# A change to a kernel

A Trainium2 kernel in Tile for eight cores. Each change is traced through the code before it is run; then its result is given, and at the end why.

## The inputs

From the reference program:

~~~python
kernel_name = 'mk_xattn_ffn_d1_seqx_r4_ef2cb3'
~~~

The reference program's inputs, by name, type and shape, before any split over the cores:

~~~text
x: bfloat16 [16, 256, 512]
fside_S2_0: bfloat16 [256]
ctx_2048: bfloat16 [16, 256, 512]
L0_xattn_k: bfloat16 [32, 512]
L0_ffn_gate_w: bfloat16 [64, 512]
L0_ffn_gate_up_proj: bfloat16 [64, 512, 384]
L0_ffn_down_proj: bfloat16 [64, 192, 512]
L0_ffn_shared_gate_w: bfloat16 [384, 512]
L0_ffn_shared_up_w: bfloat16 [384, 512]
L0_ffn_shared_down_w: bfloat16 [512, 384]
~~~

## The kernel

This version passes the check below. Parts that the changes do not touch are left out, as marked.

~~~python
import concourse.bass as bass
from concourse import mybir
from concourse.libnrt import PhysicalAddress, get_dma_mask_from_physical, logical_to_physical_core_id
from concourse.masks import make_identity
F16 = mybir.dt.float16
BF = mybir.dt.bfloat16
F32 = mybir.dt.float32
I32 = mybir.dt.int32
U32 = mybir.dt.uint32
ALU = mybir.AluOpType
ACT = mybir.ActivationFunctionType
AX = mybir.AxisListType
MESH = ("core_a", "core_b", "hbm")
NB, NH, NI, L, P = 16, 4, 8, 512, 128
NL = 11
NE = NB - NL
PL, PE_ = 8 * NL, 16 * NE
W = 520
EPS = 1e-5
def input_shard_spec():
    return {
        "x": (None, MESH, None),
        "ctx_2048": (None, MESH, None),
        "fside_S2_0": (MESH,),
        "L0_xattn_k": (MESH, None),
        "L0_ffn_gate_up_proj": (MESH, None, None),
        "L0_ffn_down_proj": (MESH, None, None),
    }
def kernel(tc, ins, outs):
# ... lines 30 to 33 left out
    gw_d = ins["L0_ffn_gate_w"]
    gu_d, dn_d = ins["L0_ffn_gate_up_proj"], ins["L0_ffn_down_proj"]
    sg_d, su_d, sd_d = ins["L0_ffn_shared_gate_w"], ins["L0_ffn_shared_up_w"], ins["L0_ffn_shared_down_w"]
    kp = nc.dram_tensor("kpad", [NH, 640], BF)
    agd = nc.dram_tensor("agd", [8, NH, P, L], F16)
    snd = nc.dram_tensor("snd", [2048 + 1024, W], BF)
    x2d = nc.dram_tensor("x2d", [NH * P, L], BF)
    dense = nc.dram_tensor("dense", [4096 + 1024, L], BF)
    from contextlib import ExitStack
    def rev(ap):
        return ap[:, ::-1]
    with ExitStack() as es:
        cst = es.enter_context(tc.sbuf_pool(name="cst", bufs=1))
        wk = es.enter_context(tc.sbuf_pool(name="wk", bufs=2))
        ps = es.enter_context(tc.psum_pool(name="ps", bufs=1))
        st1 = es.enter_context(ExitStack())
        yp = st1.enter_context(tc.sbuf_pool(name="yp", bufs=1))
        def pst(shape, dt, tag, bufs):
            return ps.tile(shape, dt, name=tag, tag=tag, bufs=bufs)
        zk = cst.tile([NH, 128], BF, name="zk")
        nc.vector.memset(zk[:], 0.0)
        wz = cst.tile([P, L], F16, name="wz")
        nc.vector.memset(wz[:], 0.0)
        x_sb = cst.tile([P, NH, L], BF, name="x_sb", tag="rc0")
        c_sb = cst.tile([P, NH, L], BF, name="c_sb", tag="rc1")
        T = cst.tile([P, NH, L], BF, name="T", tag="rc2")
        kap = kp[:, :]
        skb = cst.tile([P, 32], BF, name="skb")
        gw = yp.tile([64, L], BF, name="gw")
        sgw = yp.tile([P, 3, L], BF, name="sgw")
        suw = yp.tile([P, 3, L], BF, name="suw")
        sdw = cst.tile([P, 4, 384], BF, name="sdw")
        wgA = [cst.tile([P, 4, 4, 2, P], BF, name="wgA%d" % q) for q in range(2)]
        wgB = [cst.tile([P, 4, 4, 2, 64], BF, name="wgB%d" % q) for q in range(2)]
        wdn = cst.tile([P, 8, 2, L], BF, name="wdn")
        zt = yp.tile([P, 4, W], BF, name="zt")
        def load_xc(h):
            nc.sync.dma_start(out=x_sb[:, h, :], in_=x_d[:, h * NI:(h + 1) * NI, :].rearrange("b i l -> i b l"))
            nc.sync.dma_start(out=c_sb[:, h, :], in_=c_d[:, h * NI:(h + 1) * NI, :].rearrange("b i l -> i b l"))
        with tc.manual_schedule(engines={mybir.EngineType.SP, mybir.EngineType.Activation}):
            nc.scalar.dma_start(out=kp[:, 128:640], in_=k_d[:, :])
            warm = cst.tile([NH, 1], F32, name="warm")
            nc.scalar.activation(out=warm[:], in_=zk[:, 0:1], func=ACT.Exp)
            nc.sync.dma_start(out=x_sb[:, 0, :], in_=x_d[:, 0:NI, :].rearrange("b i l -> i b l"))
            nc.scalar.dma_start(out=kp[:, 0:128], in_=zk[:])
            nc.sync.dma_start(out=c_sb[:, 0, :], in_=c_d[:, 0:NI, :].rearrange("b i l -> i b l"))
            nc.sync.dma_start(out=skb[:], in_=sk_d[:].unsqueeze(0).to_broadcast([P, 32]))
            for h in range(NH):
                (nc.sync if h else nc.scalar).dma_start(out=T[:, h, :], in_=bass.AP(kap.tensor, 1 + 640 * h, [[1, P], [1, L]]))
                if h + 1 < NH:
                    load_xc(h + 1)
            nc.sync.dma_start(out=gw[:], in_=gw_d[:, :])
            nc.sync.dma_start(out=sgw[:], in_=sg_d[:, :].rearrange("(a p) f -> p a f", p=P))
            nc.sync.dma_start(out=suw[:], in_=su_d[:, :].rearrange("(a p) f -> p a f", p=P))
            nc.sync.dma_start(out=sdw[:], in_=sd_d[:, :].rearrange("(a p) f -> p a f", p=P))
            for e in range(8):
                gue = gu_d[e].rearrange("(p a) (k c) -> p (a k) c", a=4, k=2)
                nc.sync.dma_start(out=wgA[e // 4][:, e % 4].rearrange("p a k c -> p (a k) c"), in_=gue[:, :, 0:P])
                nc.sync.dma_start(out=wgB[e // 4][:, e % 4].rearrange("p a k c -> p (a k) c"), in_=gue[:, :, P:192])
            nc.sync.dma_start(out=wdn[:, :, 0, :], in_=dn_d[:, 0:P, :].rearrange("e p l -> p e l"))
            nc.sync.dma_start(out=wdn[64:P, :, 1, :], in_=dn_d[:, P:192, :].rearrange("e p l -> p e l"))
        idh = cst.tile([P, P], F16, name="idh")
        idb = cst.tile([P, P], BF, name="idb")
        E = cst.tile([P, NB], F16, name="E")
        Sel = cst.tile([P, 8 * 144], F16, name="Sel")
        Mi = cst.tile([P, NI], F32, name="Mi")
        skm = cst.tile([P, NH, NI], F32, name="skm")
        skp = cst.tile([P, NH], F32, name="skp")
        Bo = cst.tile([P, NH, P], F16, name="Bo")
        U = cst.tile([P, P], F16, name="U")
        Ui = cst.tile([P, P], F16, name="Ui")
        io_t = cst.tile([P, 32], F32, name="io_t")
        io_p = cst.tile([P, 1], F32, name="io_p")
        io_1 = cst.tile([P, P, 4], BF, name="io_1")
        th = cst.tile([P, 4], F32, name="th")
        io_e = cst.tile([P, P, 8], F16, name="io_e")
        dump = cst.tile([P, 8], F32, name="dump")
        pi = cst.tile([P, 1], I32, name="pi")
        pr = cst.tile([P, 2], I32, name="pr")
        prf = cst.tile([P, 2], F32, name="prf")
        E8 = cst.tile([P, 8], F32, name="E8")
        R8 = cst.tile([P, P], F16, name="R8")
        rs2 = cst.tile([P, 4, 8], F16, name="rs2")
        rst = cst.tile([P, 8, 32], F16, name="rst")
        RH = cst.tile([P, 8, 68], F16, name="RH")
        mhalf = cst.tile([P, 1], F32, name="mhalf")
        ones = cst.tile([P, 1], F32, name="ones")
        gwT = cst.tile([P, 4, 64], BF, name="gwT")
        eb = cst.tile([P, 8, W], BF, name="eb")
        xe = cst.tile([PE_, 2, L], BF, name="xe")
        xq = cst.tile([PL, 4, L], BF, name="xq")
        fe = cst.tile([PE_, 2, L], BF, name="fe")
        falle = cst.tile([PE_, 2, 8, L], BF, name="falle")
        def keep_warm(n):
            hot = pst([P, L], F32, "sm", 1)
            for _ in range(n):
                nc.tensor.matmul(hot[:], lhsT=wz[:, 0:P], rhs=wz[:], start=True, stop=True)
        def const_0():
            nc.gpsimd.memset(mhalf[:], -0.5)
            nc.gpsimd.memset(ones[:], 1.0)
            nc.gpsimd.memset(idh[:], 0.0)
            nc.gpsimd.affine_select(out=idh[:], in_=idh[:], pattern=[[-1, P]], compare_op=ALU.not_equal, fill=1.0, base=0, channel_multiplier=1)
            nc.vector.memset(Sel[:], 0.0)
        def const_1():
            with nc.allow_low_precision(reason="0/1 entries"):
                nc.vector.tensor_reduce(out=E[:], in_=idh[:].rearrange("p (i b) -> p b i", b=NB), axis=AX.X, op=ALU.add)
            nc.vector.tensor_copy(Sel[:].rearrange("p (j x) -> p j x", x=144)[:, :, 0:NB], E[:].unsqueeze(1).to_broadcast([P, NI, NB]))
            nc.vector.tensor_copy(idb[:], idh[:])
        def const_2():
            nc.vector.tensor_reduce(out=Mi[:], in_=idh[:].rearrange("p (i b) -> p i b", b=NB), axis=AX.X, op=ALU.add)
            nc.vector.tensor_tensor(out=skm[:], in0=skb[:].rearrange("p (h i) -> p h i", i=NI), in1=Mi[:].unsqueeze(1).to_broadcast([P, NH, NI]), op=ALU.mult)
            nc.vector.tensor_reduce(out=skp[:], in_=skm[:], axis=AX.X, op=ALU.add)
        def const_Bo(h):
            nc.gpsimd.tensor_scalar(out=Bo[:, h, :].rearrange("p (j b) -> p j b", b=NB), in0=E[:].unsqueeze(1).to_broadcast([P, NI, NB]), scalar1=skp[:, h:h + 1], scalar2=None, op0=ALU.mult)
        def const_3():
            tg = pst([P, 4, 64], BF, "sm", 1)
            for f in range(4):
                nc.tensor.transpose(tg[:, f, :], gw[:, f * P:(f + 1) * P], idb[0:64, 0:64])
            nc.scalar.copy(gwT[:], tg[:])
        def const_4():
            nc.gpsimd.memset(zt[:], 0.0)
            nc.gpsimd.memset(eb[:, :, L:W], 0.0)
            for q in range(4):
                nc.sync.dma_start(out=snd[q * 512:(q + 1) * 512, :].rearrange("(p a) f -> p a f", a=4), in_=zt[:])
        def const_5():
            nc.gpsimd.memset(U[:], 1.0)
            nc.gpsimd.affine_select(out=U[:], in_=U[:], pattern=[[1, P]], compare_op=ALU.is_gt, fill=0.0, base=0, channel_multiplier=-1)
            nc.gpsimd.memset(Ui[:], 1.0)
            nc.gpsimd.affine_select(out=Ui[:], in_=Ui[:], pattern=[[1, P]], compare_op=ALU.is_ge, fill=0.0, base=0, channel_multiplier=-1)
            nc.gpsimd.iota(io_e[:], pattern=[[1, P], [0, 8]], base=0, channel_multiplier=0, allow_small_or_imprecise_dtypes=True)
            nc.gpsimd.iota(io_t[:], pattern=[[1, 32]], base=0, channel_multiplier=0, allow_small_or_imprecise_dtypes=True)
            nc.gpsimd.iota(io_p[:], pattern=[[1, 1]], base=0, channel_multiplier=1, allow_small_or_imprecise_dtypes=True)
            nc.gpsimd.iota(th[:], pattern=[[1, 4]], base=0, channel_multiplier=0, allow_small_or_imprecise_dtypes=True)
            nc.gpsimd.iota(io_1[:], pattern=[[1, P], [0, 4]], base=1, channel_multiplier=0, allow_small_or_imprecise_dtypes=True)
            nc.gpsimd.iota(dump[:], pattern=[[128, 8]], base=2048, channel_multiplier=1, allow_small_or_imprecise_dtypes=True)
            nc.gpsimd.iota(pi[:], pattern=[[1, 1]], base=0, channel_multiplier=1)
        def const_6():
            nc.gpsimd.memset(rs2[:], 1.0)
            nc.gpsimd.memset(rs2[:, :, 0:1], 0.0)
            nc.gpsimd.memset(rst[:], 1.0)
            nc.gpsimd.memset(rst[:, :, 0:1], 0.0)
            nc.gpsimd.memset(RH[:, :, 35:36], 1.0)
            nc.vector.tensor_scalar(out=pr[:, 0:1], in0=pi[:], scalar1=7, scalar2=9, op0=ALU.bitwise_and, op1=ALU.logical_shift_left)
            nc.vector.tensor_scalar(out=pr[:, 1:2], in0=pi[:], scalar1=3, scalar2=None, op0=ALU.logical_shift_right)
            nc.vector.tensor_reduce(out=E8[:], in_=idh[:].rearrange("p (b r) -> p r b", r=8), axis=AX.X, op=ALU.add)
            nc.vector.tensor_tensor(out=R8[:].rearrange("p (b r) -> p b r", r=8), in0=U[:].rearrange("p (b r) -> p b r", r=8), in1=E8[:].unsqueeze(1).to_broadcast([P, 16, 8]), op=ALU.mult)
            nc.vector.tensor_copy(prf[:], pr[:])
            nc.vector.tensor_copy(RH[:, :, 33:35], prf[:].unsqueeze(1).to_broadcast([P, 8, 2]))
        WT_g = cst.tile([P, 4, 384], BF, name="WT_g")
        WT_u = cst.tile([P, 4, 384], BF, name="WT_u")
        WT_d = cst.tile([P, 3, L], BF, name="WT_d")
        def weight_T(blocks):
            t = pst([P, 8, P], BF, "y", 2)
            q = 0
            for src, dst, n, a in blocks:
                for f in range(n):
                    nc.tensor.transpose(t[:, q + f, :], src[:, a, f * P:(f + 1) * P], idb[:])
                q += n
            q = 0
            for src, dst, n, a in blocks:
                nc.scalar.copy(dst[:, :, a * P:(a + 1) * P], t[:, q:q + n, :])
                q += n
        xnT = cst.tile([P, 4, NH, P], F16, name="xnT", tag="rc3")
        x2b = yp.tile([P, NH, L], BF, name="x2b")
        S = cst.tile([64, NB, NH, NI], BF, name="S")
        RT = cst.tile([P, 8, 32], BF, name="RT")
        rs_x = cst.tile([P, NH], F32, name="rs_x")
        mv_x = cst.tile([P, NH, 2], F32, name="mv_x")
        hq = cst.tile([P, 3, 4, PL], F16, name="hq")
        he = cst.tile([P, 3, 2, PE_], F16, name="he")
        vs, crs, ws, vcT, css, accs, xns, lgs, mxs, nms, exs, sms, rss, mvs, wts = ({} for _ in range(15))
        kvs, ys, yes, ycs = {}, {}, {}, {}
        def stats_x(h):
            st = wk.tile([P, 6], F32, name="stx")
            nc.vector.bn_stats(out=st[:], in_=x_sb[:, h, :])
            nc.vector.bn_aggr(out=mv_x[:, h, :], in_=st[:])
            nc.vector.tensor_scalar(out=rs_x[:, h:h + 1], in0=mv_x[:, h, 1:2], scalar1=EPS, scalar2=None, op0=ALU.add)
            nc.gpsimd.tensor_tensor(out=rs_x[:, h:h + 1], in0=rs_x[:, h:h + 1], in1=mhalf[:], op=ALU.pow)
        def prep(h):
            crs[h] = wk.tile([P, L], F16, name="cr")
            nc.gpsimd.tensor_copy(crs[h][:], c_sb[:, h, ::-1])
            vs[h] = wk.tile([P, L], F16, name="v")
            nc.vector.tensor_scalar(out=vs[h][:], in0=x_sb[:, h, ::-1], scalar1=mv_x[:, h, 0:1], scalar2=rs_x[:, h:h + 1], op0=ALU.subtract, op1=ALU.mult)
        def prep_w(h):
            ws[h] = wk.tile([P, L], F16, name="w_")
            nc.gpsimd.tensor_tensor(out=ws[h][:], in0=vs[h][:], in1=crs[h][:], op=ALU.mult)
        def prep_T(h):
            t = pst([P, 8, P], F16, "tp", 1)
            for m in range(4):
                nc.tensor.transpose(t[:, m, :], vs[h][:, (3 - m) * P:(4 - m) * P], idh[:])
            for m in range(4):
                nc.tensor.transpose(t[:, 4 + m, :], crs[h][:, (3 - m) * P:(4 - m) * P], idh[:])
            vcT[h] = wk.tile([P, 8, P], F16, name="vcT")
            nc.scalar.copy(vcT[h][:], t[:])
        def kv(s):
            h, g = divmod(s, 4)
            kvs[s] = yp.tile([P, 4, 2, P], F16, name="KV", bufs=4)
            for jj in range(2):
                j = g * 2 + jj
                va = vcT[h][:, 0:4, :].rearrange("p m (i b) -> p m i b", b=NB)
                ca = vcT[h][:, 4:8, j * 16:(j + 1) * 16].unsqueeze(2).to_broadcast([P, 4, NI, NB])
                nc.vector.tensor_tensor(out=kvs[s][:, :, jj, :].rearrange("p m (i b) -> p m i b", b=NB), in0=va, in1=ca, op=ALU.mult)
        def Y(s):
            h, g = divmod(s, 4)
            y = ys[s] = pst([P, 2, L], F32, "y", 2)
            for jj in range(2):
                for m in range(4):
                    nc.tensor.matmul(y[:, jj, m * P:], lhsT=kvs[s][:, m, jj, :], rhs=T[:, h, 0:L - m * P], start=(m == 0), stop=(m == 3), skip_group_check=True)
        def YE(s):
            yes[s] = yp.tile([P, 2, L], F16, name="ye", bufs=3)
            nc.scalar.copy(yes[s][:], ys[s][:])
        def YC(s):
            h, g = divmod(s, 4)
            ycs[s] = yp.tile([P, 2, L], F16, name="yc", bufs=3)
            nc.vector.tensor_tensor(out=ycs[s][:], in0=yes[s][:], in1=c_sb[:, h, :].unsqueeze(1).to_broadcast([P, 2, L]), op=ALU.mult)
        def SL(s):
            h, g = divmod(s, 4)
            if g == 0:
                accs[h] = pst([P, L], F32, "acc", 2)
                nc.tensor.matmul(accs[h][:], lhsT=idb[:], rhs=x_sb[:, h, :], start=True, stop=False)
            if g == 3:
                nc.tensor.matmul(accs[h][:], lhsT=idh[:], rhs=css[h][:], start=False, stop=False)
            for jj in range(2):
                j = g * 2 + jj
                nc.tensor.matmul(accs[h][:], lhsT=Sel[:, j * P:(j + 1) * P], rhs=ycs[s][:, jj, :], start=False, stop=(j == 7))
        def SP(h):
            sp_ = pst([P, L], F32, "sm", 1)
            nc.tensor.matmul(sp_[:], lhsT=Bo[:, h, :], rhs=ws[h][:], start=True, stop=True)
            lgs["sp"] = sp_
        def CS(h):
            css[h] = wk.tile([P, L], F16, name="cs")
            nc.vector.tensor_tensor(out=css[h][:], in0=lgs["sp"][:, ::-1], in1=c_sb[:, h, :], op=ALU.mult)
        def ln_a(h):
            st = wk.tile([P, 6], F32, name="bst")
            mvs[h] = wk.tile([P, 2], F32, name="bmv")
            rss[h] = wk.tile([P, 1], F32, name="brs")
            nc.vector.bn_stats(out=st[:], in_=accs[h][:])
            nc.vector.bn_aggr(out=mvs[h][:], in_=st[:])
            nc.vector.tensor_scalar(out=rss[h][:], in0=mvs[h][:, 1:2], scalar1=EPS, scalar2=None, op0=ALU.add)
            nc.gpsimd.tensor_tensor(out=rss[h][:], in0=rss[h][:], in1=mhalf[:], op=ALU.pow)
        n_ag = [0]
        def ln_b(h, cc):
            nb = wk.tile([P, 1], F32, name="nb")
            nc.vector.scalar_tensor_tensor(out=nb[:], in0=mvs[h][:, 0:1], scalar=-1.0, in1=rss[h][:], op0=ALU.mult, op1=ALU.mult)
            xns[h] = wk.tile([P, L], F16, name="xn")
            nc.scalar.activation(out=xns[h][:], in_=accs[h][:], func=ACT.Identity, bias=nb[:], scale=rss[h][:])
            n_ag[0] += cc.remote_dma_broadcast_einops(agd[:, h, :, :], xns[h][:], remote_sem=sem_ag, repeat="R p l -> S R p l")
            nc.scalar.copy(x2b[:, h, :], accs[h][:])
            nc.sync.dma_start(out=x2d[h * P:(h + 1) * P, :], in_=x2b[:, h, :])
        def g_T(h):
            t3 = pst([P, 4, P], F16, "tp", 1)
            for m in range(4):
                nc.tensor.transpose(t3[:, m, :], xns[h][:, m * P:(m + 1) * P], idh[:])
            nc.scalar.copy(xnT[:, :, h, :], t3[:])
        def g_lg(h):
            lg = lgs[h] = pst([P, 64], F32, "sm", 1)
            for f in range(4):
                nc.tensor.matmul(lg[:], lhsT=xnT[:, f, h, :], rhs=gwT[:, f, :], start=(f == 0), stop=(f == 3))
            mxs[h] = wk.tile([P, 8], F32, name="mx")
            nc.vector.max(out=mxs[h][:], in_=lg[:])
            nms[h] = wk.tile([P, 1], F32, name="nm")
            nc.vector.tensor_scalar(out=nms[h][:], in0=mxs[h][:, 0:1], scalar1=-1.0, scalar2=None, op0=ALU.mult)
        def g_ex(h):
            exs[h] = wk.tile([P, 64], F32, name="ex")
            sms[h] = wk.tile([P, 1], F32, name="smx")
            nc.scalar.activation(out=exs[h][:], in_=lgs[h][:], func=ACT.Exp, bias=nms[h][:], scale=1.0, accum_out=sms[h][:])
        def g_wt(h):
            rc = wk.tile([P, 1], F32, name="rc")
            nc.vector.reciprocal(rc[:], sms[h][:])
            nc.vector.tensor_scalar(out=exs[h][:], in0=exs[h][:], scalar1=rc[:], scalar2=1e-30, op0=ALU.mult, op1=ALU.max)
            wts[h] = wk.tile([P, 64], BF, name="wt")
            nc.vector.scalar_tensor_tensor(out=wts[h][:], in0=lgs[h][:], scalar=mxs[h][:, 5:6], in1=exs[h][:], op0=ALU.is_ge, op1=ALU.mult)
        def g_S(h):
            t4 = pst([64, P], BF, "sm", 1)
            nc.tensor.transpose(t4[:], wts[h][:], idb[:])
            nc.vector.tensor_copy(S[:, :, h, :].rearrange("e b j -> e j b"), t4[:].rearrange("e (j b) -> e j b", b=NB))
        def sh_mm(dst, W, a, lo, hi):
            for f in range(4):
                nc.tensor.matmul(dst[:, lo:hi], lhsT=W[:, f, a * P:(a + 1) * P], rhs=xnT[:, f].rearrange("p h t -> p (h t)")[:, lo:hi], start=(f == 0), stop=(f == 3))
        with tc.collective(replica_groups=G8, shared_outs=[agd[:], RT[:]], sems=2) as cc:
            sem_ag, sem_rt = cc.sems
            with tc.manual_schedule(engines={mybir.EngineType.PE, mybir.EngineType.DVE, mybir.EngineType.Activation, mybir.EngineType.Pool}):
# ... lines 316 to 327 left out
                for s in range(16):
# ... lines 329 to 360 left out
                    elif g == 2:
# ... lines 362 to 371 left out
                        if h >= 2:
                            g_S(h - 2)
                    else:
                        YC(s - 1)
                        if s + 2 < 16:
# ... lines 377 to 394 left out
                g_wt(2)
                weight_T([(suw, WT_u, 4, 0), (suw, WT_u, 4, 1)])
                g_S(2)
                ln_b(3, cc)
                gu_p = pst([P, 2, L], F32, "y", 2)
                sh_mm(gu_p[:, 0, :], WT_g, 0, 0, 384)
                g_T(3)
                sh_mm(gu_p[:, 1, :], WT_u, 0, 0, 256)
                g_lg(3)
                g_ex(3)
                g_wt(3)
                weight_T([(sgw, WT_g, 4, 2), (suw, WT_u, 4, 2)])
                g_S(3)
            for w in range(2):
                nc.sync.dma_start(out=xe[:, w, :], in_=x2d[:, :].rearrange("(w t b) l -> w t b l", w=2, b=NB)[w][:, NL:NB])
            for q in range(4):
                nc.sync.dma_start(out=xq[:, q, :], in_=x2d[:, :].rearrange("(m q b) l -> q m b l", q=4, b=NB)[q][:, 0:NL])
            n_rt = cc.remote_dma_broadcast_einops(RT[:], S[:].rearrange("e b h j -> e b (h j)"), remote_sem=sem_rt,
                                                  rearrange="R (S a) b t -> S (b R) a t")
            cc.wait_inc(sem_rt, n_rt, acquire=[RT[:]])
            cc.wait_inc(sem_ag, n_ag[0], acquire=[agd[:]])
        M = cst.tile([P, 8, 32], F16, name="M")
        C = cst.tile([P, 8, 32], F16, name="C")
        ge = cst.tile([P, 2, P, 8], F16, name="ge")
        be = cst.tile([P, 2, 8], F16, name="be")
        RHn = cst.tile([P, 8, 68], F16, name="RHn")
        Gs = cst.tile([P, 8, 4], F32, name="Gs")
        r0 = cst.tile([P, 8], F32, name="r0")
        cm = cst.tile([P, 8, 32], F32, name="cm")
        eq = cst.tile([P, 8, 32], F32, name="eq")
        u_ = cst.tile([P, 8], F32, name="u_")
        row = cst.tile([P, 8], F32, name="row")
        gi = cst.tile([P, 8], I32, name="gi")
        sr = cst.tile([P, 8], F32, name="sr")
        si = cst.tile([P, 8], I32, name="si")
        ww = cst.tile([P, 8], F32, name="ww")
        gx = cst.tile([P, 8, L], F16, name="gx")
        K = cst.tile([P, 8, 32], F16, name="K")
        cnt = cst.tile([P, 4, 8], F16, name="cnt")
        ci = cst.tile([P, 4, 8], F16, name="ci")
        RB = cst.tile([P, 2, 8, 4], F16, name="RB")
        bf_ = cst.tile([P, 8, 32], F16, name="bf_")
        D4 = cst.tile([P, 8, 4], F32, name="D4")
        uq = cst.tile([P, 8], F32, name="uq")
        bd = cst.tile([P, 8, 31], F16, name="bd")
        ui = cst.tile([P, 8], I32, name="ui")
        Bs = cst.tile([P, 8, 4], F32, name="Bs")
        g4 = cst.tile([P, 8, 4], F32, name="g4")
        hp_ = cst.tile([P, 8], F32, name="hp_")
        cv = cst.tile([P, 8], F32, name="cv")
        pos = cst.tile([P, 8], F32, name="pos")
        okv = cst.tile([P, 8], F32, name="okv")
        ov = cst.tile([P, 8], BF, name="ov")
        ovs = cst.tile([P, 8, 8], BF, name="ovs")
        ovn = cst.tile([P, 1], F32, name="ovn")
        ovi = cst.tile([1, 1], I32, name="ovi")
        giu, siu = gi[:].bitcast(U32), si[:].bitcast(U32)
        agf = agd[:].rearrange("r h p l -> (r h p) l")
        HV = (slice(0, 4), slice(4, 8))
        def early(ap):
            return ap.rearrange("p (m q b) -> p m q b", q=4, b=NB)[:, :, :, 0:NL]
        def late(ap):
            return ap.rearrange("p (t b) -> p t b", b=NB)[:, :, NL:NB]
        def by_q(ap):
            return ap.rearrange("p q (m b) -> p m q b", b=NL)
        def by_w(ap):
            return ap.rearrange("p w (t b) -> p (w t) b", b=NE)
        def sh_act(a, gu_p):
            sg = wk.tile([P, 512], F16, name="sg")
            nc.scalar.activation(out=sg[:], in_=gu_p[:, 0, :], func=ACT.Silu)
            nc.vector.tensor_tensor(out=by_q(hq[:, a]), in0=early(gu_p[:, 1, :]), in1=early(sg[:]), op=ALU.mult)
            nc.vector.tensor_tensor(out=by_w(he[:, a]), in0=late(gu_p[:, 1, :]), in1=late(sg[:]), op=ALU.mult)
        with tc.manual_schedule(engines={mybir.EngineType.PE, mybir.EngineType.DVE, mybir.EngineType.Activation, mybir.EngineType.Pool}):
            sh_mm(gu_p[:, 0, :], WT_g, 0, 384, 512)
            sh_mm(gu_p[:, 1, :], WT_u, 0, 256, 512)
            nc.vector.tensor_scalar(out=M[:], in0=RT[:], scalar1=0.0, scalar2=None, op0=ALU.is_gt)
            nc.vector.tensor_tensor_scan(out=C[:].rearrange("p e t -> p (e t)"), data0=rst[:].rearrange("p e t -> p (e t)"), data1=M[:].rearrange("p e t -> p (e t)"), initial=0.0, op0=ALU.mult, op1=ALU.add)
            sh_act(0, gu_p)
            nc.scalar.copy(RH[:, :, 36:68], RT[:])
            nc.scalar.copy(RH[:, :, 0:32], C[:])
            gu1 = pst([P, 2, L], F32, "y", 2)
            sh_mm(gu1[:, 0, :], WT_g, 1, 0, 512)
            sh_mm(gu1[:, 1, :], WT_u, 1, 0, 512)
            bp = pst([P, 2, 8], F32, "sm", 1)
            nc.tensor.matmul(bp[:, 0, :], lhsT=U[:], rhs=C[:, :, 31], start=True, stop=True)
            nc.tensor.matmul(bp[:, 1, :], lhsT=Ui[:], rhs=C[:, :, 31], start=True, stop=True)
            nc.vector.tensor_scalar(out=be[:], in0=bp[:], scalar1=255.0, scalar2=None, op0=ALU.min)
            nc.vector.tensor_copy(RH[:, :, 32], be[:, 0, :])
            nc.scalar.mul(RHn[:], RH[:], -1.0)
            for w in range(2):
                nc.vector.tensor_tensor(out=ge[:, w], in0=io_e[:], in1=be[:, w, :].unsqueeze(1).to_broadcast([P, P, 8]), op=ALU.is_ge)
            gu2 = pst([P, 2, L], F32, "y", 2)
            sh_mm(gu2[:, 0, :], WT_g, 2, 0, 512)
            sh_act(1, gu1)
            Gp = []
# ... lines 490 to 495 left out
            def each(f):
                for q in range(2):
                    f(q, HV[q])
# ... lines 499 to 521 left out
            def bucket_1():
                nc.vector.tensor_tensor(out=K[:], in0=C[:], in1=be[:, 0, :].unsqueeze(2).to_broadcast([P, 8, 32]), op=ALU.add)
                nc.vector.scalar_tensor_tensor(out=K[:], in0=K[:], scalar=128.0, in1=M[:], op0=ALU.is_le, op1=ALU.mult)
                with nc.allow_low_precision(reason="counts up to 8"):
                    nc.vector.tensor_reduce(out=cnt[:].rearrange("p q e -> p e q"), in_=K[:].rearrange("p e (m q) -> p e q m", q=4), axis=AX.X, op=ALU.add)
                nc.vector.tensor_tensor_scan(out=ci[:].rearrange("p q e -> p (q e)"), data0=rs2[:].rearrange("p q e -> p (q e)"), data1=cnt[:].rearrange("p q e -> p (q e)"), initial=0.0, op0=ALU.mult, op1=ALU.add)
            def bucket_2():
                rp = pst([P, NH], F32, "acc", 2)
                nc.tensor.matmul(rp[:], lhsT=R8[:], rhs=ci[:, :, 7], start=True, stop=True)
                nc.vector.tensor_tensor(out=ci[:], in0=ci[:], in1=cnt[:], op=ALU.subtract)
                nc.vector.tensor_tensor(out=RB[:, 0], in0=ci[:].rearrange("p q e -> p e q"), in1=rp[:].unsqueeze(1).to_broadcast([P, 8, NH]), op=ALU.add)
                nc.vector.tensor_scalar(out=RB[:, 1], in0=RB[:, 0], scalar1=-1.0, scalar2=None, op0=ALU.mult)
            def bucket_3():
                Bp = pst([P, 8, NH], F32, "acc", 2)
                for e in range(8):
                    for w in range(2):
                        nc.tensor.matmul(Bp[:, e, :], lhsT=ge[:, w, :, e], rhs=RB[:, w, e, :], start=(w == 0), stop=(w == 1))
                nc.vector.tensor_tensor(out=bd[:], in0=bf_[:, :, 1:32], in1=bf_[:, :, 0:31], op=ALU.subtract)
                nc.vector.tensor_tensor(out=bf_[:, :, 1:32], in0=bd[:], in1=cm[:, :, 1:32], op=ALU.mult)
                nc.vector.tensor_tensor(out=bf_[:, :, 0], in0=bf_[:, :, 0], in1=cm[:, :, 0], op=ALU.mult)
                nc.vector.tensor_copy(ui[:], u_[:])
                nc.vector.tensor_scalar(out=ui[:], in0=ui[:], scalar1=3, scalar2=None, op0=ALU.bitwise_and)
                nc.vector.tensor_copy(uq[:], ui[:])
                nc.vector.tensor_reduce(out=D4[:], in_=bf_[:].rearrange("p e (m q) -> p e q m", q=4), axis=AX.X, op=ALU.add)
                nc.vector.tensor_tensor(out=g4[:], in0=uq[:].unsqueeze(2).to_broadcast([P, 8, NH]), in1=th[:].unsqueeze(1).to_broadcast([P, 8, NH]), op=ALU.is_equal)
                nc.vector.tensor_tensor(out=row[:], in0=row[:], in1=Gs[:, :, 2], op=ALU.add)
                nc.vector.tensor_tensor(out=D4[:], in0=Bp[:], in1=D4[:], op=ALU.add)
            def bucket_4():
                nc.vector.tensor_tensor(out=cv[:], in0=u_[:], in1=uq[:], op=ALU.subtract)
                nc.vector.tensor_tensor(out=Bs[:], in0=D4[:], in1=g4[:], op=ALU.mult)
                nc.vector.scalar_tensor_tensor(out=cv[:], in0=cv[:], scalar=NL / 4.0, in1=Gs[:, :, 2], op0=ALU.mult, op1=ALU.add)
                nc.vector.tensor_reduce(out=pos[:], in_=Bs[:], axis=AX.X, op=ALU.add)
                nc.vector.tensor_scalar(out=eb[:, :, L], in0=cv[:], scalar1=1.0, scalar2=None, op0=ALU.add)
                nc.vector.scalar_tensor_tensor(out=hp_[:], in0=Gs[:, :, 2], scalar=NL - 0.5, in1=Gs[:, :, 3], op0=ALU.is_le, op1=ALU.mult)
                nc.vector.scalar_tensor_tensor(out=okv[:], in0=pos[:], scalar=63.5, in1=hp_[:], op0=ALU.is_le, op1=ALU.mult)
                nc.vector.scalar_tensor_tensor(out=sr[:], in0=Gs[:, :, 1], scalar=0.125, in1=pos[:], op0=ALU.mult, op1=ALU.add)
                nc.vector.scalar_tensor_tensor(out=sr[:], in0=uq[:], scalar=512.0, in1=sr[:], op0=ALU.mult, op1=ALU.add)
                nc.vector.tensor_tensor(out=sr[:], in0=sr[:], in1=dump[:], op=ALU.subtract)
                nc.vector.tensor_tensor(out=sr[:], in0=sr[:], in1=okv[:], op=ALU.mult)
                nc.vector.tensor_tensor(out=si[:], in0=sr[:], in1=dump[:], op=ALU.add)
                nc.vector.tensor_tensor(out=ov[:], in0=Gs[:, :, 3], in1=okv[:], op=ALU.subtract)
            gxTs, gys, hds, scat = {}, {}, {}, []
            sls = [cst.tile([P, 2, P], F16, name="sl%d" % q) for q in range(2)]
            for q in range(2):
                nc.gpsimd.memset(sls[q][:], 0.0)
            def x_T(e):
                t = pst([P, 4, P], F16, "sm" if e % 2 else "tp", 1)
                for f in range(4):
                    nc.tensor.transpose(t[:, f, :], gx[:, e, :].rearrange("s (p a) -> s a p", a=4)[:, f, :], idh[:])
                gxTs[e] = wk.tile([P, 4, P], F16, name="gxT")
                nc.vector.tensor_copy(gxTs[e][:], t[:])
            def x_gu(e):
                gy = pst([P, 2, L], F32, "y", 2)
                gu = gy[:, 0, 0:384].rearrange("p (a t) -> p a t", a=3)
                for a in range(3):
                    for f in range(4):
                        w = wgA[e // 4][:, e % 4, f, a, :] if a < 2 else wgB[e // 4][:, e % 4, f].rearrange("p k c -> p (k c)")
                        nc.tensor.matmul(gu[:, a, :], lhsT=w, rhs=gxTs[e][:, f, :], start=(f == 0), stop=(f == 3))
                sl = sls[e % 2]
                nc.scalar.activation(out=sl[:, 0, :], in_=gu[:, 0, :], func=ACT.Silu)
                nc.scalar.activation(out=sl[64:P, 1, :], in_=gu[0:64, 2, :], func=ACT.Silu)
                hds[e] = wk.tile([P, 2, P], F16, name="hd")
                nc.vector.tensor_tensor(out=hds[e][:], in0=gu[:, 1:3, :], in1=sl[:], op=ALU.mult)
            def x_dn(e):
                eo = pst([P, L], F32, "acc", 2)
                nc.tensor.matmul(eo[:], lhsT=hds[e][:, 0, :], rhs=wdn[:, e, 0, :], start=True, stop=False)
                nc.tensor.matmul(eo[:], lhsT=hds[e][64:P, 1, :], rhs=wdn[64:P, e, 1, :], start=False, stop=True)
                nc.scalar.activation(out=eb[:, e, 0:L], in_=eo[:], func=ACT.Copy, scale=ww[:, e:e + 1])
                d = nc.gpsimd.indirect_dma_start(out=snd[:, :], out_offset=bass.IndirectOffsetOnAxis(ap=siu[:, e:e + 1], axis=0),
                                                 in_=eb[:, e, :], in_offset=None)
                for p in scat:
                    tc.declare_no_dep(d.ins, p.ins, reason="the rows of two experts' slots differ")
                scat.append(d)
            bucket_1()
            bucket_2()
            x_T(0)
        st1.close()
        fl = es.enter_context(tc.sbuf_pool(name="fl", bufs=1))
        falls = [fl.tile([PL, 8, L], BF, name="fall%d" % q) for q in range(4)]
        rcv = [cst.tile([P, 4, W], BF, name="rcv%d" % q, tag="rc%d" % q) for q in range(4)]
        fin = cst.tile([P, NH, L], BF, name="fin")
        with tc.collective(replica_groups=G8, shared_outs=[r[:] for r in rcv] + [ovs[:], falle[:]] + [f[:] for f in falls], sems=10) as cc:
            with tc.manual_schedule(engines={mybir.EngineType.PE, mybir.EngineType.DVE, mybir.EngineType.Activation, mybir.EngineType.Pool, mybir.EngineType.SP}):
                for e in range(8):
                    if e + 1 < 8:
                        x_T(e + 1)
                    x_gu(e)
                    if e == 0:
                        bucket_3()
                        n1 = cc.remote_dma_broadcast_einops(falle[:], fe[:], remote_sem=cc.sems[4], repeat="R p w l -> S p w R l")
                        cc.wait_inc(cc.sems[4], n1, acquire=[falle[:]])
                    if e == 1:
                        bucket_4()
                        n1 = cc.remote_dma_broadcast_einops(ovs[:], ov[:], remote_sem=cc.sems[5], repeat="R p e -> S p R e")
                        cc.wait_inc(cc.sems[5], n1, acquire=[ovs[:]])
                    if e == 4:
                        for w in range(2):
                            nc.sync.dma_start(out=out[:, :, :].rearrange("b (r w t) l -> w t b r l", w=2, t=16)[w][:, NL:NB], in_=falle[:, w])
                    if e >= 1:
                        x_dn(e - 1)
                x_dn(7)
                for q in range(4):
                    n1 = cc.remote_dma_broadcast_einops(rcv[q][:], snd[q * 512:(q + 1) * 512, :], remote_sem=cc.sems[q], rearrange="R (S a k) n -> S (k R) a n", sizes={"a": 4})
                    for p in scat:
                        tc.add_manual_dep(cc.last_trigger.ins, p.ins.name, mybir.DependencyInfo(mybir.DependencyClass.Sync, mybir.DependencyReason.DATA), reason="every expert's rows")
                    cc.wait_inc(cc.sems[q], n1, acquire=[rcv[q][:]])
                os_ = []
                for q in range(4):
                    o = pst([PL, L], F32, "acc" if q < 2 else "y", 2)
                    os_.append(o)
                    for a in range(3):
                        nc.tensor.matmul(o[:], lhsT=hq[:, a, q, :], rhs=WT_d[:, a, :], start=(a == 0), stop=False)
                    nc.tensor.matmul(o[:], lhsT=idb[0:PL, 0:PL], rhs=xq[:, q, :], start=False, stop=False)
                keep_warm(8)
                for q in range(4):
                    cl = wk.tile([P, 4], BF, name="cl")
                    nc.vector.tensor_copy(cl[:], rcv[q][:, :, L])
                    oh = wk.tile([P, PL, 4], BF, name="oh")
                    nc.vector.tensor_tensor(out=oh[:], in0=io_1[:, 0:PL], in1=cl[:].unsqueeze(1).to_broadcast([P, PL, 4]), op=ALU.is_equal)
                    for a in range(4):
                        nc.tensor.matmul(os_[q][:], lhsT=oh[:, :, a], rhs=rcv[q][:, a, 0:L], start=False, stop=(a == 3))
                    nc.scalar.copy(fin[0:PL, q, :], os_[q][:])
                nc.vector.tensor_reduce(out=ovn[:], in_=ovs[:].rearrange("p r e -> p (r e)"), axis=AX.X, op=ALU.add)
                on_ = pst([1, 1], F32, "sm", 1)
                nc.tensor.matmul(on_[:], lhsT=ovn[:], rhs=ones[:], start=True, stop=True)
                nc.vector.tensor_copy(ovi[:], on_[:])
            for arm in tc.SwitchCoreId([mybir.EngineType.Pool, mybir.EngineType.SP], n=512):
                rank = arm.logical % 8
                phys = [logical_to_physical_core_id(arm.logical - rank + r, arm.node_id_4, trn_type="TRN2") for r in range(8)]
                pa = PhysicalAddress.from_phys(phys[0], node_id=arm.node_id_4)
                total = sum(bin(get_dma_mask_from_physical(p, phys[0])).count("1") for p in phys[1:])
                for q in range(4):
                    if rank == 0:
                        nc.gpsimd.tensor_copy(falls[q][:, 0], fin[0:PL, q])
                        cc.wait_inc(cc.sems[6 + q], total, acquire=[falls[q][:]])
                        nc.sync.dma_start(out=out[:, :, :].rearrange("b (r m q) l -> q m b r l", m=8, q=4)[q][:, 0:NL], in_=falls[q][:])
                    else:
                        cc.remote_dma(falls[q][:, rank], fin[0:PL, q], remote_sem=cc.sems[6 + q], pid=pa.pnc, routing_id=pa.rid,
                                      dma_engine_mask=get_dma_mask_from_physical(arm.pa.phys, phys[0]))
        full = nc.values_load(ovi[:], min_val=0, max_val=65536)
        with tc.If(full > 0):
            fs, fi = cst.tile([P, 8], F32, name="fs"), cst.tile([P, 8], I32, name="fi")
            rout = cst.tile([P, NH, L], BF, name="rout", tag="gx")
            x2r = cst.tile([P, NH, L], BF, name="x2r", tag="rc0")
            zr = cst.tile([P, 4, L], BF, name="zr", tag="rc1")
            fallf = [cst.tile([P, 8, L], BF, name="fallf%d" % h, tag=("wgA0", "wgA1", "wgB0", "wgB1")[h]) for h in range(NH)]
            nc.sync.dma_start(out=x2r[:], in_=x2d[:, :].rearrange("(h p) l -> p h l", p=P))
            nc.vector.memset(zr[:], 0.0)
            for q in range(8):
                nc.sync.dma_start(out=dense[q * 512:(q + 1) * 512, :].rearrange("(p a) f -> p a f", a=4), in_=zr[:])
            nc.vector.tensor_scalar(out=dump[:], in0=dump[:], scalar1=2048.0, scalar2=None, op0=ALU.add)
            nc.vector.tensor_tensor(out=fs[:], in0=row[:], in1=dump[:], op=ALU.subtract)
            nc.vector.tensor_tensor(out=fs[:], in0=fs[:], in1=Gs[:, :, 3], op=ALU.mult)
            nc.vector.tensor_tensor(out=fi[:], in0=fs[:], in1=dump[:], op=ALU.add)
            fiu = fi[:].bitcast(U32)
            for e in range(8):
                nc.gpsimd.indirect_dma_start(out=dense[:, :], out_offset=bass.IndirectOffsetOnAxis(ap=fiu[:, e:e + 1], axis=0),
                                             in_=eb[:, e, 0:L], in_offset=None, compute_op=ALU.add)
            with tc.collective(replica_groups=G8, shared_outs=[rout[:]], shared_ins=[dense[:]], sems=1) as cc:
                n1 = cc.remote_dma_broadcast_einops(rout[:], dense[0:4096, :], remote_sem=cc.sems[0], reduce="R (S h p) n -> S p h n", op=ALU.add, sizes={"h": NH})
                cc.wait_inc(cc.sems[0], n1, acquire=[rout[:]], acquire_for_writing=[dense[:]])
            hid = cst.tile([P, 3, NH * P], F16, name="hid", tag="rc3")
            for a in range(3):
                nc.vector.tensor_copy(early(hid[:, a, :]), by_q(hq[:, a]))
                nc.vector.tensor_copy(late(hid[:, a, :]), by_w(he[:, a]))
            for h in range(NH):
                o = pst([P, L], F32, "acc", 2)
# ... lines 689 to 691 left out
                nc.vector.tensor_tensor(out=fin[:, h, :], in0=o[:], in1=rout[:, h, :], op=ALU.add)
            with tc.collective(replica_groups=G8, shared_outs=[f[:] for f in fallf], sems=1) as cc:
                n1 = sum(cc.remote_dma_broadcast_einops(fallf[h][:], fin[:, h], remote_sem=cc.sems[0], repeat="R p l -> S p R l") for h in range(NH))
                cc.wait_inc(cc.sems[0], n1, acquire=[f[:] for f in fallf])
            for h in range(NH):
                nc.sync.dma_start(out=out[:, :, :].rearrange("b (r h j) l -> h j b r l", j=NI, h=NH)[h], in_=fallf[h][:])
~~~

## The check

Each version is built for the chip and then run in the instruction-level simulator with its race detector on. The run must end, and the outputs must be finite and agree with the reference within bounds. A version can fail by a data race, a semaphore race, a deadlock, NaN or inf, wrong values, a read of memory that it has not written, or a refusal by the build. The simulator fills memory that was never written with NaN and refuses most reads of bytes that still belong to an earlier tile. Tile gives a tile its slot at its first write; tiles of one tag take their slots in the order in which the code first writes them, while other ready work may be reordered; a deadlock over slots is found when the kernel is built.

## Change 1, to the kernel above

~~~diff
--- before.py
+++ after.py
@@ -63,8 +63,8 @@
         sgw = yp.tile([P, 3, L], BF, name="sgw")
         suw = yp.tile([P, 3, L], BF, name="suw")
         sdw = cst.tile([P, 4, 384], BF, name="sdw")
-        wgA = [cst.tile([P, 4, 4, 2, P], BF, name="wgA%d" % q) for q in range(2)]
-        wgB = [cst.tile([P, 4, 4, 2, 64], BF, name="wgB%d" % q) for q in range(2)]
+        wgu = [cst.tile([P, 2, 4, 2, 192], BF, name="wgu%d" % q, tag="big%d" % q) for q in range(4)]
+        sls = [cst.tile([P, 2, P], F16, name="sl%d" % q) for q in range(2)]
         wdn = cst.tile([P, 8, 2, L], BF, name="wdn")
         zt = yp.tile([P, 4, W], BF, name="zt")
         def load_xc(h):
@@ -87,9 +87,7 @@
             nc.sync.dma_start(out=suw[:], in_=su_d[:, :].rearrange("(a p) f -> p a f", p=P))
             nc.sync.dma_start(out=sdw[:], in_=sd_d[:, :].rearrange("(a p) f -> p a f", p=P))
             for e in range(8):
-                gue = gu_d[e].rearrange("(p a) (k c) -> p (a k) c", a=4, k=2)
-                nc.sync.dma_start(out=wgA[e // 4][:, e % 4].rearrange("p a k c -> p (a k) c"), in_=gue[:, :, 0:P])
-                nc.sync.dma_start(out=wgB[e // 4][:, e % 4].rearrange("p a k c -> p (a k) c"), in_=gue[:, :, P:192])
+                nc.sync.dma_start(out=wgu[e // 2][:, e % 2].rearrange("p a k c -> p (a k c)"), in_=gu_d[e].rearrange("(p a) f -> p (a f)", a=4))
             nc.sync.dma_start(out=wdn[:, :, 0, :], in_=dn_d[:, 0:P, :].rearrange("e p l -> p e l"))
             nc.sync.dma_start(out=wdn[64:P, :, 1, :], in_=dn_d[:, P:192, :].rearrange("e p l -> p e l"))
         idh = cst.tile([P, P], F16, name="idh")
@@ -210,12 +208,12 @@
             nc.vector.tensor_scalar(out=rs_x[:, h:h + 1], in0=mv_x[:, h, 1:2], scalar1=EPS, scalar2=None, op0=ALU.add)
             nc.gpsimd.tensor_tensor(out=rs_x[:, h:h + 1], in0=rs_x[:, h:h + 1], in1=mhalf[:], op=ALU.pow)
         def prep(h):
-            crs[h] = wk.tile([P, L], F16, name="cr")
+            crs[h] = yp.tile([P, L], F16, name="cr", bufs=2)
             nc.gpsimd.tensor_copy(crs[h][:], c_sb[:, h, ::-1])
-            vs[h] = wk.tile([P, L], F16, name="v")
+            vs[h] = yp.tile([P, L], F16, name="v", bufs=2)
             nc.vector.tensor_scalar(out=vs[h][:], in0=x_sb[:, h, ::-1], scalar1=mv_x[:, h, 0:1], scalar2=rs_x[:, h:h + 1], op0=ALU.subtract, op1=ALU.mult)
         def prep_w(h):
-            ws[h] = wk.tile([P, L], F16, name="w_")
+            ws[h] = yp.tile([P, L], F16, name="w_", bufs=2)
             nc.gpsimd.tensor_tensor(out=ws[h][:], in0=vs[h][:], in1=crs[h][:], op=ALU.mult)
         def prep_T(h):
             t = pst([P, 8, P], F16, "tp", 1)
@@ -223,7 +221,7 @@
                 nc.tensor.transpose(t[:, m, :], vs[h][:, (3 - m) * P:(4 - m) * P], idh[:])
             for m in range(4):
                 nc.tensor.transpose(t[:, 4 + m, :], crs[h][:, (3 - m) * P:(4 - m) * P], idh[:])
-            vcT[h] = wk.tile([P, 8, P], F16, name="vcT")
+            vcT[h] = yp.tile([P, 8, P], F16, name="vcT", bufs=2)
             nc.scalar.copy(vcT[h][:], t[:])
         def kv(s):
             h, g = divmod(s, 4)
@@ -261,7 +259,7 @@
             nc.tensor.matmul(sp_[:], lhsT=Bo[:, h, :], rhs=ws[h][:], start=True, stop=True)
             lgs["sp"] = sp_
         def CS(h):
-            css[h] = wk.tile([P, L], F16, name="cs")
+            css[h] = yp.tile([P, L], F16, name="cs", bufs=2)
             nc.vector.tensor_tensor(out=css[h][:], in0=lgs["sp"][:, ::-1], in1=c_sb[:, h, :], op=ALU.mult)
         def ln_a(h):
             st = wk.tile([P, 6], F32, name="bst")
@@ -275,7 +273,7 @@
         def ln_b(h, cc):
             nb = wk.tile([P, 1], F32, name="nb")
             nc.vector.scalar_tensor_tensor(out=nb[:], in0=mvs[h][:, 0:1], scalar=-1.0, in1=rss[h][:], op0=ALU.mult, op1=ALU.mult)
-            xns[h] = wk.tile([P, L], F16, name="xn")
+            xns[h] = yp.tile([P, L], F16, name="xn", bufs=2)
             nc.scalar.activation(out=xns[h][:], in_=accs[h][:], func=ACT.Identity, bias=nb[:], scale=rss[h][:])
             n_ag[0] += cc.remote_dma_broadcast_einops(agd[:, h, :, :], xns[h][:], remote_sem=sem_ag, repeat="R p l -> S R p l")
             nc.scalar.copy(x2b[:, h, :], accs[h][:])
@@ -413,6 +411,9 @@
                                                   rearrange="R (S a) b t -> S (b R) a t")
             cc.wait_inc(sem_rt, n_rt, acquire=[RT[:]])
             cc.wait_inc(sem_ag, n_ag[0], acquire=[agd[:]])
+        st1.close()
+        fl = es.enter_context(tc.sbuf_pool(name="fl", bufs=1))
+        wgB = fl.tile([P, 8, 4, 2, 64], BF, name="wgB")
         M = cst.tile([P, 8, 32], F16, name="M")
         C = cst.tile([P, 8, 32], F16, name="C")
         ge = cst.tile([P, 2, P, 8], F16, name="ge")
@@ -465,6 +466,10 @@
             nc.vector.tensor_tensor(out=by_q(hq[:, a]), in0=early(gu_p[:, 1, :]), in1=early(sg[:]), op=ALU.mult)
             nc.vector.tensor_tensor(out=by_w(he[:, a]), in0=late(gu_p[:, 1, :]), in1=late(sg[:]), op=ALU.mult)
         with tc.manual_schedule(engines={mybir.EngineType.PE, mybir.EngineType.DVE, mybir.EngineType.Activation, mybir.EngineType.Pool}):
+            for e in range(8):
+                nc.gpsimd.tensor_copy(wgB[:, e], wgu[e // 2][:, e % 2, :, :, P:192])
+            for q in range(2):
+                nc.gpsimd.memset(sls[q][:], 0.0)
             sh_mm(gu_p[:, 0, :], WT_g, 0, 384, 512)
             sh_mm(gu_p[:, 1, :], WT_u, 0, 256, 512)
             nc.vector.tensor_scalar(out=M[:], in0=RT[:], scalar1=0.0, scalar2=None, op0=ALU.is_gt)
@@ -561,9 +566,6 @@
                 nc.vector.tensor_tensor(out=si[:], in0=sr[:], in1=dump[:], op=ALU.add)
                 nc.vector.tensor_tensor(out=ov[:], in0=Gs[:, :, 3], in1=okv[:], op=ALU.subtract)
             gxTs, gys, hds, scat = {}, {}, {}, []
-            sls = [cst.tile([P, 2, P], F16, name="sl%d" % q) for q in range(2)]
-            for q in range(2):
-                nc.gpsimd.memset(sls[q][:], 0.0)
             def x_T(e):
                 t = pst([P, 4, P], F16, "sm" if e % 2 else "tp", 1)
                 for f in range(4):
@@ -575,7 +577,7 @@
                 gu = gy[:, 0, 0:384].rearrange("p (a t) -> p a t", a=3)
                 for a in range(3):
                     for f in range(4):
-                        w = wgA[e // 4][:, e % 4, f, a, :] if a < 2 else wgB[e // 4][:, e % 4, f].rearrange("p k c -> p (k c)")
+                        w = wgu[e // 2][:, e % 2, f, a, 0:P] if a < 2 else wgB[:, e, f].rearrange("p k c -> p (k c)")
                         nc.tensor.matmul(gu[:, a, :], lhsT=w, rhs=gxTs[e][:, f, :], start=(f == 0), stop=(f == 3))
                 sl = sls[e % 2]
                 nc.scalar.activation(out=sl[:, 0, :], in_=gu[:, 0, :], func=ACT.Silu)
@@ -587,30 +589,33 @@
                 nc.tensor.matmul(eo[:], lhsT=hds[e][:, 0, :], rhs=wdn[:, e, 0, :], start=True, stop=False)
                 nc.tensor.matmul(eo[:], lhsT=hds[e][64:P, 1, :], rhs=wdn[64:P, e, 1, :], start=False, stop=True)
                 nc.scalar.activation(out=eb[:, e, 0:L], in_=eo[:], func=ACT.Copy, scale=ww[:, e:e + 1])
+            def x_sc(e):
                 d = nc.gpsimd.indirect_dma_start(out=snd[:, :], out_offset=bass.IndirectOffsetOnAxis(ap=siu[:, e:e + 1], axis=0),
                                                  in_=eb[:, e, :], in_offset=None)
                 for p in scat:
                     tc.declare_no_dep(d.ins, p.ins, reason="the rows of two experts' slots differ")
                 scat.append(d)
+            x_T(0)
             bucket_1()
-            bucket_2()
-            x_T(0)
-        st1.close()
-        fl = es.enter_context(tc.sbuf_pool(name="fl", bufs=1))
         falls = [fl.tile([PL, 8, L], BF, name="fall%d" % q) for q in range(4)]
         rcv = [cst.tile([P, 4, W], BF, name="rcv%d" % q, tag="rc%d" % q) for q in range(4)]
         fin = cst.tile([P, NH, L], BF, name="fin")
         with tc.collective(replica_groups=G8, shared_outs=[r[:] for r in rcv] + [ovs[:], falle[:]] + [f[:] for f in falls], sems=10) as cc:
             with tc.manual_schedule(engines={mybir.EngineType.PE, mybir.EngineType.DVE, mybir.EngineType.Activation, mybir.EngineType.Pool, mybir.EngineType.SP}):
                 for e in range(8):
-                    if e + 1 < 8:
-                        x_T(e + 1)
-                    x_gu(e)
                     if e == 0:
-                        bucket_3()
+                        x_gu(0)
+                        x_T(1)
+                        bucket_2()
                         n1 = cc.remote_dma_broadcast_einops(falle[:], fe[:], remote_sem=cc.sems[4], repeat="R p w l -> S p w R l")
                         cc.wait_inc(cc.sems[4], n1, acquire=[falle[:]])
+                    else:
+                        if e + 1 < 8:
+                            x_T(e + 1)
+                        x_gu(e)
                     if e == 1:
+                        bucket_3()
+                    if e == 2:
                         bucket_4()
                         n1 = cc.remote_dma_broadcast_einops(ovs[:], ov[:], remote_sem=cc.sems[5], repeat="R p e -> S p R e")
                         cc.wait_inc(cc.sems[5], n1, acquire=[ovs[:]])
@@ -619,7 +624,12 @@
                             nc.sync.dma_start(out=out[:, :, :].rearrange("b (r w t) l -> w t b r l", w=2, t=16)[w][:, NL:NB], in_=falle[:, w])
                     if e >= 1:
                         x_dn(e - 1)
+                    if e == 2:
+                        x_sc(0)
+                    if e >= 2:
+                        x_sc(e - 1)
                 x_dn(7)
+                x_sc(7)
                 for q in range(4):
                     n1 = cc.remote_dma_broadcast_einops(rcv[q][:], snd[q * 512:(q + 1) * 512, :], remote_sem=cc.sems[q], rearrange="R (S a k) n -> S (k R) a n", sizes={"a": 4})
                     for p in scat:
@@ -664,7 +674,7 @@
             rout = cst.tile([P, NH, L], BF, name="rout", tag="gx")
             x2r = cst.tile([P, NH, L], BF, name="x2r", tag="rc0")
             zr = cst.tile([P, 4, L], BF, name="zr", tag="rc1")
-            fallf = [cst.tile([P, 8, L], BF, name="fallf%d" % h, tag=("wgA0", "wgA1", "wgB0", "wgB1")[h]) for h in range(NH)]
+            fallf = [cst.tile([P, 8, L], BF, name="fallf%d" % h, tag="big%d" % h) for h in range(NH)]
             nc.sync.dma_start(out=x2r[:], in_=x2d[:, :].rearrange("(h p) l -> p h l", p=P))
             nc.vector.memset(zr[:], 0.0)
             for q in range(8):
~~~

### Trace

1. The diff, hunk by hunk.
   - `wgA`, `wgB` in `cst` become four `wgu` tiles (tags `big0..3`); `sls` is declared earlier.
   - The weight load becomes one DMA per expert.
   - `cr`, `v`, `w_`, `vcT`, `cs`, `xn` move from `wk` to `yp` with `bufs=2`.
   - `st1.close()` and pool `fl` move to just after the first collective; a new `wgB` lives in `fl`.
   - Pool gains eight copies `wgu`→`wgB` and the two `sls` memsets, at the head of the second block.
   - `x_gu` takes new weight operands.
   - `x_dn` loses its scatter, which becomes `x_sc`.
   - `x_T(0)` precedes `bucket_1`; `bucket_2`, `bucket_3` and `bucket_4` move to e = 0, 1, 2.
   - `fallf` uses tags `big%d`.

2. Weight layout. The old view `"(p a) (k c) -> p (a k) c"`, a=4, k=2, gave c = 192, so each row has 384 columns. The new destination is [128, 4·2·192 = 1536]; the source `"(p a) f -> p (a f)"` is [128, 4·384 = 1536]. Column f = k·192 + c on both sides. Expert 0 goes to `wgu[0][:, 0]`, expert 3 to `wgu[1][:, 1]`, expert 7 to `wgu[3][:, 1]`. In `x_gu`, `wgu[e // 2][:, e % 2, f, a, 0:P]` is the former `wgA[..., f, a, :]`. The layout agrees.

3. The copy `nc.gpsimd.tensor_copy(wgB[:, e], wgu[e // 2][:, e % 2, :, :, P:192])` has [128,4,2,64] on each side. Both are SBUF, bf16, same partitions, so it is legal for Pool; no PSUM is involved. All eight experts of `wgB` are written before `x_gu(0)` in program order, and Tile adds the Pool-to-PE wait. `wgB[:, e, f]` rearranged is [128,128], contiguous, so `(k c)` is one free dim for the third lhsT.

4. Space. Old weight slots were raised by the `fallf` tags to 4 × 8192 = 32768 bytes; new `big` slots are max(6144, 8192) × 4 = 32768. `wk` loses 2·1024·5 + 2·2048 = 14336 bytes. The visible old `yp` sum is 1024 + 3072 + 3072 + 4160 + 4096 + 8192 + 6144 + 6144 = 35904; the new one is 50240. `fl` is 8192 + 4·8192 = 40960, below 50240. The peak change is −14336 + 14336 = 0.

5. Does the early close cut off a later reader of `yp`? The tiles are `gw` (read by `const_3`), `sgw`/`suw` (last printed `weight_T([(sgw, WT_g, 4, 2), (suw, WT_u, 4, 2)])`, inside the first collective), `zt`, `x2b`, `KV`, `ye`, `yc` and the six moved ones. After the close the printed code reads `xnT`, `WT_g`, `WT_u`, `WT_d`, `hq`, `he`, `xq`, `xe`, all in `cst`. `x2b` is read only by the DMA to `x2d` in `ln_b`. Lines 490 to 495 and 499 to 521 of the second block are not printed; no printed line puts a `yp` use there.

6. Could `wgB` overwrite `xn` while the remote broadcast still reads it? The source `xns[h][:]` is an operand of an instruction that Tile tracks, and a two-slot `xn` already had to be released by its send before h = 2 could overwrite it. The release of the `yp` tiles depends on all their accessors, and `wgB`'s first write waits on those releases. The waited accessors all come earlier in the code, so no cycle is formed.

7. `falls` as remote destinations: they now share `fl` with `wgB` at distinct slots, and they remain in `shared_outs`, so the collective's entry still covers the earlier owners of those bytes. `wgB` and `falls` are both live during the experts and need separate slots, which their distinct tags give.

8. `sls` memsets: on Pool, before the left-out gathers in the queue. ACT writes `sl[:, 0, :]` whole and `sl[64:P, 1, :]`; the rest of plane 1 (partitions 0 to 63) is read by `hds` and comes from the memset. It precedes `x_gu(0)`; the zero bytes stay.

9. Expert loop by hand.
   - Before it: `x_T(0)`, `bucket_1`.
   - e=0: `x_gu(0)`, `x_T(1)`, `bucket_2`, `falle` send.
   - e=1: `x_T(2)`, `x_gu(1)`, `bucket_3`, `x_dn(0)`.
   - e=2: `x_T(3)`, `x_gu(2)`, `bucket_4`, `ovs` send, `x_dn(1)`, `x_sc(0)`, `x_sc(1)`.
   - e=5: `x_T(6)`, `x_gu(5)`, `x_dn(4)`, `x_sc(4)`.
   - e=7: `x_gu(7)`, `x_dn(6)`, `x_sc(6)`; then `x_dn(7)`, `x_sc(7)`.

   Each expert scatters exactly once, so `scat` has eight entries before the `rcv` sends add manual dependencies on them.

10. Does a scatter read an index or column not yet written? `si` and `eb[:, :, L]` come from `bucket_4` at e=2, ahead of `x_sc(0)`. `eb[:, e, 0:L]` comes from `x_dn(e)`, always emitted ahead. Columns past L come from the `eb` memset, then L is overwritten. `x_dn(0)` at e=1 precedes `bucket_4`, but it needs only `hds`, `wdn` and `ww`, which no bucket function writes. Every byte has an earlier writer.

11. Bucket chain: `bucket_1` writes `cnt`, `ci`; `bucket_2` reads them and writes `RB`; `bucket_3` reads `RB`, writes `D4`, `g4`, `uq`; `bucket_4` reads those. The order is kept. `ov` is written in `bucket_4` just before its send.

12. Slots and deadlock. `gxT` has two: `x_T(2)` waits for `x_gu(0)`, emitted earlier. `hd` has two: `x_gu(2)` at e=2 waits for `x_dn(0)` at e=1. `acc` is taken in order `rp`, `Bp`, `eo(0)`, `eo(1)`; each reader is emitted inside its own function. `tp`/`sm` alternate, each drained by a DVE copy in `x_T`. On PE, the `rp` matmul waits for `ci`, which DVE produces after `x_T(0)`'s copy; that copy waits for PE transposes issued earlier. No backward wait appears. The PSUM total stays 2+4+1+1 = 8 banks.

13. Remote waits: the `ovs` wait now stands before the first scatter. Each core's `ov` send depends on its own `bucket_4`, not on a scatter or on another core's scatter, so the cores do not wait in a ring. The semaphore assignment 0–3, 4, 5, 6–9 is unchanged.

14. Tail: `fallf` takes `big0..3`, whose readers are `x_gu` and the Pool copies, all earlier. The slots hold 8192 bytes, which `fallf` needs.

15. Weighing: no printed line gives a fault. The riskiest access is the first write of `wgB` over freed `yp` memory, closed by the releases that follow every `yp` accessor; left-out lines are the residue. The forecast is a pass.

Verdict before the run: it passes the check (chance of passing: 83 in 100).

### Result

The version passed the check.

## Why change 1 passed

A near version read memory that it had not written, or went out of bounds:

~~~text
concourse.bass_interp.WorkerFailure: Worker process crashed during simulation: 1 (exit code 1), 2 (exit code 1), 3 (exit code 1), 4 (exit code 1), 5 (exit code 1), 6 (exit code 1), 7 (exit code 1), 8 (exit code 1)
Worker 1 raised RuntimeError: Attempt to read data for sbuf tensor si_904 (id: 198) accessed memory that's uninitialized
(The other workers' errors are in this exception's `raised`, and on stderr.)
~~~

From that version to this one:

~~~diff
--- before.py
+++ after.py
@@ -590,4 +590,5 @@
                 nc.tensor.matmul(eo[:], lhsT=hds[e][64:P, 1, :], rhs=wdn[64:P, e, 1, :], start=False, stop=True)
                 nc.scalar.activation(out=eb[:, e, 0:L], in_=eo[:], func=ACT.Copy, scale=ww[:, e:e + 1])
+            def x_sc(e):
                 d = nc.gpsimd.indirect_dma_start(out=snd[:, :], out_offset=bass.IndirectOffsetOnAxis(ap=siu[:, e:e + 1], axis=0),
                                                  in_=eb[:, e, :], in_offset=None)
@@ -624,5 +625,10 @@
                     if e >= 1:
                         x_dn(e - 1)
+                    if e == 2:
+                        x_sc(0)
+                    if e >= 2:
+                        x_sc(e - 1)
                 x_dn(7)
+                x_sc(7)
                 for q in range(4):
                     n1 = cc.remote_dma_broadcast_einops(rcv[q][:], snd[q * 512:(q + 1) * 512, :], remote_sem=cc.sems[q], rearrange="R (S a k) n -> S (k R) a n", sizes={"a": 4})
~~~

The place where the near version broke is the order between writing `si` and reading it. In the original loop `bucket_4()` ran at e = 1, ahead of `x_dn(0)`, whose scatter takes its row indices from `siu`, a view of `si`. Change 1 moves `bucket_4()` to e = 2, while `x_dn(0)` stays at e = 1.

In the near version the scatter was still inside `x_dn`. At e = 1 it would read `siu[:, 0:1]` before `nc.vector.tensor_tensor(out=si[:], in0=sr[:], in1=dump[:], op=ALU.add)` stood anywhere ahead of it. Tile orders a read after writes earlier in the code, so nothing held it. The message names `si_904` and uninitialized memory, which fits that read.

The passing version splits off `def x_sc(e)`. At e = 2 `bucket_4()` comes first, then `x_dn(1)`, then `x_sc(0)` and `x_sc(1)`. Later trips run `x_sc(e - 1)`, and `x_sc(7)` follows `x_dn(7)`: eight scatters, each after `si`, column L and its own `eb[:, e, 0:L]`. `x_dn(0)` itself needs no index, only `hds`, `wdn` and `ww`.

The rule, a first write before the first read, comes from the check and the message.

On a chip. No chip run of this version is shown, and a pass in the simulator leaves that open.

The trace in hindsight. The forecast was right. Step 10 decided it: `si` and `eb[:, :, L]` come from `bucket_4` at e = 2, ahead of `x_sc(0)`; step 9's run of the loop supplies the order. One detail of step 13 is off, without weight for the verdict: the `ovs` wait does not come to stand before the first scatter only "now", since in the kernel above it already followed `bucket_4()` at e = 1, ahead of `x_dn(0)`. Such a wait by default only declares a count and holds no engine; later accesses to `ovs` on this core wait for it. Step 4's sums recount: 14336 bytes moved, `yp` from 35904 to 50240, `fl` 40960.

Step 15 ranked the reuse of `yp` memory by `wgB` as the riskiest access, but the near run shows the order on `si` to be the one that failed. The pass settles, for the simulator, the doubts over that reuse and over slot deadlock. Steps 5 and 8 leaned partly on left-out lines, and step 7 on the collective's entry.

To carry over. When a change delays the code that computes scatter indices, run the loop by hand and check that every scatter, the first included, is emitted after the index write, even if the scatter sits inside a helper that was not moved.
